# A change to a kernel

A Trainium2 kernel in raw Bass. Each change is traced through the code before it is run; then its result is given, and at the end why.

## The kernel

This version passes the check below. Parts that the changes do not touch are left out, as marked.

~~~python
import concourse.bass as bass
from concourse import mybir
from concourse.bass import ds
from contextlib import ExitStack
F32, I32, U32 = mybir.dt.float32, mybir.dt.int32, mybir.dt.uint32
ALU, ACT, AX = mybir.AluOpType, mybir.ActivationFunctionType, mybir.AxisListType
P = 128
NODES, D = 3125, 256
EDGES = 53125
NT = 26
ROWS = NT * P
FULL = NODES // P
REST = NODES - FULL * P
ET = 416
U = 16
H = U // 2
# ... lines 17 to 22 stand in the diff
    def sb(name, shape, dt=F32):
        return stack.enter_context(nc.sbuf_tensor(g.tag + name, shape, dt))
    g.x = sb("x_nodes", [P, NT, D])
    g.xn = sb("xn_nodes", [P, NT, D])
    g.acc = sb("edge_sums", [P, NT, D])
    g.acct = sb("edge_sums_turned", [P, 2, ROWS])
    g.deg = sb("in_degree", [P, NT])
    g.srcc = sb("src_cols", [P, ET + H], I32)
    g.dstc = sb("dst_cols", [P, ET], I32)
    g.local = sb("dst_local", [P, ET + 8])
    g.window = sb("dst_window", [1, ET], I32)
    g.ident = sb("identity", [P, P])
    g.iota = sb("iota_row", [P, 2 * P])
    g.ones = sb("ones", [P, P])
    g.node_id = sb("node_id", [P, NT])
    g.eps = sb("eps", [P, 1])
# ... lines 39 to 44 stand in the diff
        sem = lambda n: nc.alloc_semaphore(g.tag + n)
        x_cleared, x_loaded, idx_loaded = sem("x_cleared"), sem("x_loaded"), sem("idx_loaded")
        consts, ident0, win = sem("consts"), sem("ident_cleared"), sem("win_ready")
        win_sum, step = sem("win_sum"), sem("window_step")
        wi = stack.enter_context(nc.sbuf_tensor(g.tag + "window_tile", [1, ET], I32))
        df = stack.enter_context(nc.sbuf_tensor(g.tag + "dst_f", [P, ET], F32))
        block = stack.enter_context(nc.Block(g.tag + "load_graph"))
        @block.sync
        def _(sp):
            sp.dma_start(g.dstc[:, :], a.dst_cols).then_inc(idx_loaded, 16)
            sp.dma_start(g.srcc[:, 0:ET], a.src_cols).then_inc(idx_loaded, 16)
            sp.wait_ge(x_cleared, 1)
            sp.dma_start(g.x[:, 0:FULL, :], a.x[0:FULL * P, :].rearrange("(t p) d -> p t d", p=P)).then_inc(x_loaded, 16)
            sp.dma_start(g.x[0:REST, FULL, :], a.x[FULL * P:NODES, :]).then_inc(x_loaded, 16)
            sp.wait_ge(x_loaded, 32)
# ... lines 60 to 70 left out
        def _(dve):
# ... lines 72 to 82 left out
            nc.vector.tensor_tensor(g.local[:, 0:ET], df[:, :], g.ps[0][:, 0:ET], ALU.subtract).then_inc(step, 1)
            dve.wait_ge(step, 3)
        @block.tensor
        def _(pe):
# ... lines 87 to 92 stand in the diff
        stat, aggr, root, inv, normed, stored = (sem("ln_" + n) for n in ("stat", "aggr", "root", "inv", "normed", "stored"))
        block = stack.enter_context(nc.Block(g.tag + "layer_norm"))
        @block.vector
# ... lines 96 to 108 left out
        def _(act):
            act.wait_ge(aggr, NT)
            nc.scalar.activation(g.rstd[:, :], g.mv[:, :, 1], ACT.Sqrt, bias=g.eps[:, 0:1]).then_inc(root, 1)
# ... lines 112 to 136 left out
def turn_sums(nc, g, name, chunks, den_t=None, den=None):
    with ExitStack() as stack:
        turned, back = nc.alloc_semaphore(g.tag + name + "_turned"), [nc.alloc_semaphore(g.tag + name + f"_back{k}") for k in range(2)]
        block = stack.enter_context(nc.Block(g.tag + name + "_turn_sums"))
        W, acc = chunks * P, g.acc[:, :, :].rearrange("p t d -> p (t d)")
# ... lines 142 to 169 left out
def sum_edges(nc, g, table, width, count_degree=False, name="sum", meanwhile=None):
    chunks = width // P
    with ExitStack() as stack:
        sem = lambda n: nc.alloc_semaphore(g.tag + name + n)
        sb = lambda n, s, d=F32: stack.enter_context(nc.sbuf_tensor(g.tag + name + n, s, d))
        gathered = [sem(f"gathered{u}") for u in range(U)]
        copied, hot, summed, added, cleared, claimed = sem("idx_copied"), sem("hot_ready"), sem("tile_summed"), sem("tile_added"), sem("acc_cleared"), sem("slot_claimed")
        idx, rows, onehot = sb("gather_idx", [P, U], I32), sb("gathered_rows", [P, U, width]), sb("onehot", [P, 4, P])
# ... lines 178 to 181 left out
            def _(pool):
                gather_sources(nc, g, pool, table, rows, idx, copied, summed, claimed, gathered)
            @block.scalar
            def _(act):
                with nc.scalar.Fori(0, ET // U) as i:
                    copy_indices(nc, g, act, i, idx, copied, summed)
            @block.sync
            def _(sp):
                if meanwhile is not None:
                    meanwhile(sp)
# ... lines 192 to 234 left out
                def _(pe):
                    for t in range(NT):
                        last = nc.tensor.matmul(g.ps[0][:, t:t + 1], deg_row[0:1, t * P:(t + 1) * P], g.ones[0:1, 0:1], start=True, stop=True)
                    last.then_inc(turned, 1)
                @block.vector
                def _(dve):
                    dve.wait_ge(turned, 1)
                    nc.vector.tensor_copy(g.deg[:, :], g.ps[0][:, 0:NT]).then_inc(placed, 1)
                    dve.wait_ge(placed, 1)
    turn_sums(nc, g, name, chunks)
def project(nc, g, name, weights, bias, width, stage, finish, chunks=2, meanwhile=None):
    K = len(weights)
    with ExitStack() as stack:
        sem = lambda n: nc.alloc_semaphore(g.tag + name + n)
        staged = [sem(f"_staged{k}") for k in range(K)]
        turned, lhs_ready, product, used = sem("_turned"), sem("_lhs_ready"), sem("_product"), sem("_used")
        rows = stack.enter_context(nc.sbuf_tensor(g.tag + name + "_rows", [P, 2, K, chunks * P], F32))
        lhs = stack.enter_context(nc.sbuf_tensor(g.tag + name + "_lhs", [P, 2, K * chunks * P], F32))
        block = stack.enter_context(nc.Block(g.tag + name))
# ... lines 254 to 259 left out
        def _(sp):
            if meanwhile is not None:
                meanwhile(sp)
        @block.gpsimd
        def _(pool):
            if any(who == "pool" for who, f in stage):
                with nc.gpsimd.Fori(0, NT // 2) as i:
                    for s in range(2):
                        staging(pool, "pool", 2 * i + s, s)
# ... lines 269 to 328 left out
        loaded = nc.alloc_semaphore(g.tag + name + "_loaded")
        block = stack.enter_context(nc.Block(g.tag + name + "_load"))
        @block.sync
        def _(sp):
            for dst, src in pairs:
                sp.dma_start(dst, src).then_inc(loaded, 16)
            sp.wait_ge(loaded, 16 * len(pairs))
def loads(nc, g, name, pairs):
    loaded = nc.alloc_semaphore(g.tag + name + "_loaded")
    def run(sp):
        for dst, src in pairs:
            sp.dma_start(dst, src).then_inc(loaded, 16)
        sp.wait_ge(loaded, 16 * len(pairs))
    return run
def rows_in(w, c=P):
    return w.rearrange("(c p) n -> p c n", p=c)
def across(v):
    return v.rearrange("(o n) -> o n", o=1).to_broadcast([P, v.shape[0]])
def layer0_gnn(nc, g, a, table):
    with ExitStack() as stack:
        sb = lambda n, s: stack.enter_context(nc.sbuf_tensor(g.tag + n, s, F32))
        w_self, w_neigh, b_self, inv = sb("w_self", [P, 2, D]), sb("w_neigh", [P, 2, D]), sb("b_self", [1, D]), sb("inv_deg", [P, NT])
        layer_norm(nc, g, table, loads(nc, g, "l0g", [(w_self[:, :, :], rows_in(a.l0g_w_self_t)), (w_neigh[:, :, :], rows_in(a.l0g_w_neigh_t)),
                                                      (b_self[:, :], a.l0g_b_self)]))
        layer0_sums(nc, g, table)
        layer0_products(nc, g, w_self, w_neigh, b_self, inv)
def layer0_sums(nc, g, table):
# ... lines 356 to 369 stand in the diff
    with ExitStack() as s2:
        step = nc.alloc_semaphore(g.tag + "inv_step")
        block = s2.enter_context(nc.Block(g.tag + "inv_degree"))
        @block.vector
        def _(dve):
            nc.vector.tensor_scalar(inv[:, :], g.deg[:, :], 1.0, None, ALU.max).then_inc(step, 1)
            dve.wait_ge(step, 1)
            nc.vector.reciprocal(inv[:, :], inv[:, :]).then_inc(step, 1)
            dve.wait_ge(step, 2)
# ... lines 379 to 382 left out
def turn_nodes(nc, g, xnt):
    with ExitStack() as stack:
        turned, placed = nc.alloc_semaphore(g.tag + "turn_turned"), [nc.alloc_semaphore(g.tag + f"turn_placed{k}") for k in range(2)]
        block = stack.enter_context(nc.Block(g.tag + "turn_nodes"))
        placing = lambda t: (xnt[:, :, t * P:(t + 1) * P], g.ps[t % 4][:, 0:D].rearrange("p (c n) -> p c n", c=2))
        @block.tensor
        def _(pe):
            for t in range(NT):
                if t >= 4:
                    pe.wait_ge(placed[t % 2], (t - 4) // 2 + 1)
                nc.tensor.transpose(g.ps[t % 4][:, 0:P], g.xn[:, t, 0:P], g.ident[:, :])
                nc.tensor.transpose(g.ps[t % 4][:, P:D], g.xn[:, t, P:D], g.ident[:, :]).then_inc(turned, 1)
        @block.vector
        def _(dve):
            for t in range(0, NT, 2):
                dve.wait_ge(turned, t + 1)
                nc.vector.tensor_copy(*placing(t)).then_inc(placed[0], 1)
        @block.scalar
        def _(act):
# ... lines 402 to 407 stand in the diff
def layer0_ffn(nc, g, a, table):
    scratch = nc.dram_tensor("score_scratch", (ROWS,), F32).ap()
    with ExitStack() as stack:
        sb = lambda n, s: stack.enter_context(nc.sbuf_tensor(g.tag + n, s, F32))
        wr, br = sb("wr_rows", [P, D]), sb("br", [P, 1])
        w1, b1, w2, b2 = sb("l0_w1", [P, 2, H0]), sb("l0_b1", [P, H0 // P]), sb("l0_w2", [P, H0 // P, D]), sb("l0_b2", [1, D])
# ... lines 414 to 417 left out
        G = 2 * P
        NF = H0 // P
        with ExitStack() as s2:
            sem = lambda n: nc.alloc_semaphore(g.tag + "mod_" + n)
            ranked, selected, hidden, active, summed, used, passed = (sem(n) for n in
                ("ranked", "selected", "hidden", "active", "summed", "used", "passed"))
            above, ahead, same = (s2.enter_context(nc.sbuf_tensor(g.tag + n, [P, NT], F32)) for n in ("above", "ahead", "same"))
            junk = s2.enter_context(nc.sbuf_tensor(g.tag + "rank_junk", [P, 3, ROWS], F32))
            before = s2.enter_context(nc.sbuf_tensor(g.tag + "before", [P, P], F32))
            dot, scored, turned_scores, copied, stored, across_in = (sem(n) for n in ("dot", "scored", "turned_scores", "scores_copied", "scores_stored", "scores_across"))
            prod, score_rows = (s2.enter_context(nc.sbuf_tensor(g.tag + n, s, F32)) for n, s in (("router_prod", [P, 4, D]), ("score_rows", [NT, P])))
            ht = s2.enter_context(nc.sbuf_tensor(g.tag + "hidden_t", [P, NF, G], F32))
            block = s2.enter_context(nc.Block(g.tag + "mod_ffn"))
            @block.gpsimd
            def _(pool):
                nc.gpsimd.affine_select(out=before[:, :], in_=g.ones[:, :], compare_op=ALU.is_gt, fill=0.0, base=0,
# ... lines 434 to 439 stand in the diff
                sp.dma_start(scratch.rearrange("(t p) -> t p", p=P), score_rows[:, :]).then_inc(stored, 16)
                sp.wait_ge(stored, 16)
                sp.dma_start(srow[:, :], across(scratch)).then_inc(across_in, 16)
# ... lines 443 to 479 left out
            def _(dve):
# ... lines 481 to 517 left out
                nc.vector.scalar_tensor_tensor(out=gate[:, :], in0=above[:, :], scalar=float(KEEP), in1=scores[:, :],
                                               op0=ALU.is_lt, op1=ALU.mult).then_inc(selected, 1)
                dve.wait_ge(selected, 3)
                dve.wait_ge(passed, NT + 1)
                dve.wait_ge(used, NT + 2)
                with nc.vector.Fori(0, NT) as t:
# ... lines 524 to 530 stand in the diff
CT = ET // CH
CE = CT * P
AW = HEADS + D + HEADS
def layer1_gnn(nc, g, a, table):
    htable = nc.dram_tensor("gat_rows", (ROWS, D), F32).ap()
    stable = nc.dram_tensor("gat_source_scores", (ROWS, HEADS), F32).ap()
    with ExitStack() as stack:
        sb = lambda n, s, d=F32: stack.enter_context(nc.sbuf_tensor(g.tag + n, s, d))
# ... lines 539 to 543 left out
        with ExitStack() as s2:
            bias = s2.enter_context(nc.sbuf_tensor(g.tag + "bias", [P, D], F32))
            load_weights(nc, g, "gat_bias", [(bias[:, :], across(a.l1g_bias))])
            step = nc.alloc_semaphore(g.tag + "out_step")
# ... lines 548 to 566 left out
        sb = lambda n, s, d=F32: stack.enter_context(nc.sbuf_tensor(g.tag + n, s, d))
        wt, w, acol, blockd = sb("w_t", [P, 2, AW]), sb("w", [P, 2, D]), sb("a_cols", [P, 4]), sb("a_blocks", [P, 2, 2 * HEADS])
        hs = sb("h_nodes", [P, NT, AW])
# ... lines 570 to 615 left out
            def _(sp):
                sp.dma_start(htable.rearrange("(t p) d -> p t d", p=P), hs[:, :, HEADS:HEADS + D]).then_inc(stored, 16)
                sp.dma_start(stable.rearrange("(t p) d -> p t d", p=P), hs[:, :, 0:HEADS]).then_inc(stored, 16)
                sp.wait_ge(stored, 32)
# ... lines 620 to 622 left out
    parts = nc.dram_tensor("attr_parts", (3, 3 * ET * P), BF16).ap()
    w_parts = nc.dram_tensor("edge_w_parts", (3, 4, D), BF16).ap()
    with ExitStack() as stack:
        sb = lambda n, s, d=F32: stack.enter_context(nc.sbuf_tensor(g.tag + "x_" + n, s, d))
        step, loaded, stored, placed = (nc.alloc_semaphore(g.tag + "x_" + n) for n in ("step", "loaded", "stored", "placed"))
        n = 3 * ET
        attr, rest, split = sb("attr", [P, n]), sb("rest", [P, n]), sb("split", [P, 3, n], BF16)
        w_rest, w_split = sb("w_rest", [4, D]), sb("w_split", [4, 3, D], BF16)
        block = stack.enter_context(nc.Block(g.tag + "split_encoding"))
# ... lines 632 to 662 left out
        sem = lambda n: nc.alloc_semaphore(g.tag + "s_" + n)
        gathered = [sem(f"gathered{u}") for u in range(U)]
        attrs = [sem(f"attrs{q}") for q in range(PARTS)]
        copied, claimed, hot, looked, encoded, relued, based, mixed, reduced = (sem(n) for n in (
            "idx_copied", "claimed", "hot", "looked_up", "encoded", "relued", "based", "mixed", "reduced"))
        sb = lambda n, s, d=F32: stack.enter_context(nc.sbuf_tensor(g.tag + "s_" + n, s, d))
        idx, rows = sb("idx", [P, U], I32), sb("rows", [P, U, HEADS])
# ... lines 670 to 673 left out
        block = stack.enter_context(nc.Block(g.tag + "edge_scores"))
        hflat = hs[:, :, :].rearrange("p t d -> p (t d)")
        @block.gpsimd
        def _(pool):
            gather_sources(nc, g, pool, stable, rows, idx, copied, based, claimed, gathered)
# ... lines 679 to 771 left out
def edge_softmax(nc, g, a, alpha):
# ... lines 773 to 775 left out
    with ExitStack() as stack:
        sem = lambda n: nc.alloc_semaphore(g.tag + "m_" + n)
        sb = lambda n, s, d=F32: stack.enter_context(nc.sbuf_tensor(g.tag + n, s, d))
        dst_loaded, turned, placed, step, diff, ends, wide, expd, back, home = (sem(n) for n in (
            "dst", "turned", "placed", "step", "diff", "ends", "wide", "exp", "back", "home"))
# ... lines 781 to 785 left out
        dist, same, before = sb("dist", [P, P], I32), sb("same_head", [P, P], I32), sb("chunk_mask", [P, 2, P])
        cand, cand2, carry, same_f, dist_f = sb("cand", [P, 2, P]), sb("cand2", [P, 2, P]), sb("carry", [P, 2]), sb("same_f", [P, P]), sb("dist_f", [P, P])
        block = stack.enter_context(nc.Block(g.tag + "edge_softmax"))
        groups = [(q, min(4, CT - q)) for q in range(0, CT, 4)]
        @block.sync
        def _(sp):
            for c in range(CH):
                sp.dma_start(dst[c * HEADS:(c + 1) * HEADS, :],
                             a.dst_row[c * CE:c * CE + CE + 2].rearrange("(o n) -> o n", o=1).to_broadcast([HEADS, CE + 2])).then_inc(dst_loaded, 16)
# ... lines 795 to 800 stand in the diff
            for k, (q, m) in enumerate(groups):
                if k >= 4:
                    pe.wait_ge(placed, k - 3)
                for i in range(m):
                    last = nc.tensor.transpose(g.ps[k % 4][:, i * P:(i + 1) * P], ordered[:, q + i, :], g.ident[:, :])
# ... lines 806 to 884 left out
        sem = lambda n: nc.alloc_semaphore(g.tag + "w_" + n)
        gathered = [sem(f"gathered{u}") for u in range(U)]
        copied, claimed, weighed, weights, summed, added, cleared = (sem(n) for n in (
            "idx_copied", "claimed", "weighed", "weights", "summed", "added", "cleared"))
        negated, far, hot = sem("negated"), sem("far"), sem("hot")
        sb = lambda n, s, d=F32: stack.enter_context(nc.sbuf_tensor(g.tag + "w_" + n, s, d))
        idx, rows = sb("idx", [P, U], I32), sb("rows", [P, U, D])
# ... lines 892 to 897 left out
            def _(pool):
                gather_sources(nc, g, pool, htable, rows, idx, copied, weighed, claimed, gathered)
# ... lines 900 to 972 left out
        sem = lambda n: nc.alloc_semaphore(g.tag + name + n)
        sb = lambda n, s, d=F32: stack.enter_context(nc.sbuf_tensor(g.tag + name + n, s, d))
        step, masks, counted, shifted, expd, zeroed, zero = (sem(n) for n in (
            "_step", "_masks", "_counted", "_shifted", "_exp", "_zeroed", "_zero"))
        wide = [P, NT, E]
        rev, valid, number, upto = sb("_rev", [P, E]), sb("_valid", [P, NT]), sb("_number", [P, NT]), sb("_upto", [P, P])
        best, first = [sb(f"_best{k}", [P, NT]) for k in range(2)], sb("_first", [P, NT])
        pick = [sb(f"_pick{k}", wide) for k in range(picks)]
        tmp, rest, every, cum, totals, incl = sb("_tmp", wide), sb("_rest", wide), sb("_every", wide), sb("_cum", wide), sb("_totals", wide), sb("_incl", wide)
# ... lines 982 to 984 left out
        block = stack.enter_context(nc.Block(g.tag + name))
        per_node = lambda v: v[:, :].unsqueeze(2).to_broadcast(wide)
# ... lines 987 to 1007 left out
        def _(pe):
            pe.wait_ge(counted, 1)
            nc.tensor.matmul(g.ps[0][:, 0:NT * E], upto[:, :], every[:, :, :].rearrange("p t e -> p (t e)"), start=True, stop=True)
            nc.tensor.matmul(g.ps[1][:, 0:NT * E], g.ones[:, :], every[:, :, :].rearrange("p t e -> p (t e)"), start=True, stop=True).then_inc(counted, 1)
        @block.scalar
        def _(act):
            act.wait_ge(shifted, 1)
            if picks == 1:
                nc.scalar.activation(expt[:, :, :], tmp[:, :, :], ACT.Exp).then_inc(expd, 1)
            else:
                nc.scalar.activation(z[:, :], z[:, :], ACT.Exp).then_inc(expd, 1)
# ... lines 1019 to 1098 left out
    sb = lambda n, s, d=F32: stack.enter_context(nc.sbuf_tensor(g.tag + name + n, s, d))
    r.weight, r.read, r.write = sb("_weight", [P, picks, NT]), sb("_read", [P, picks, NT], I32), sb("_write", [P, picks, NT], I32)
    r.expert, r.spare, r.rows = sb("_expert", [1, rows // P], I32), rows, rows
# ... lines 1102 to 1117 left out
        block = stack.enter_context(nc.Block(g.tag + name + "_send"))
        @block.gpsimd
        def _(pool):
            send(nc, pool, r, picks, src, sent)
            pool.wait_ge(sent, 16 * NT * picks)
def collect_rows(nc, g, name, r, picks, out, guard=False):
    S, G = 8, 4
    with ExitStack() as stack:
        sem = lambda n: nc.alloc_semaphore(g.tag + name + n)
        back = [sem(f"_back{s}") for s in range(S)]
        used = sem("_used")
        rows = stack.enter_context(nc.sbuf_tensor(g.tag + name + "_back_rows", [P, S, D], F32))
        block = stack.enter_context(nc.Block(g.tag + name + "_collect"))
        order = [(t, k) for t in range(NT) for k in range(picks)]
        @block.gpsimd
        def _(pool):
            for n, (t, k) in enumerate(order):
                if n >= S:
                    pool.wait_ge(used, n - S + 1)
                nc.gpsimd.indirect_dma_start(
                    rows[:, n % S, :], None, r.result,
                    bass.IndirectOffsetOnAxis(ap=r.read[:, k, t:t + 1].bitcast(U32), axis=0)).then_inc(back[n % S], 16)
# ... lines 1140 to 1181 left out
def layer1_ffn(nc, g, a, table):
    with ExitStack() as stack:
        sb = lambda n, s, d=F32: stack.enter_context(nc.sbuf_tensor(g.tag + n, s, d))
# ... lines 1185 to 1192 left out
        with ExitStack() as s2:
# ... lines 1194 to 1283 left out
            def _(dve):
                dve.sem_inc(copied, 2)
                dve.sem_inc(freed, 2)
                with nc.vector.Fori(0, E // 2) as i:
                    for s in range(2):
                        dve.wait_ge(freed, 2 * i + s + 1)
                        for n in range(NR):
                            dve.wait_ge(product, NR * (2 * i + s) + n + 2 * NR + 1)
                            nc.vector.tensor_copy(y[:, s, n, :], g.ps[6 + n % 2][:, 0:D]).then_inc(copied, 1)
# ... lines 1293 to 1298 stand in the diff
                        pool.wait_ge(copied, NR * (e + 1) + 2)
                        pool.dma_start(r.result[ds(e * SLOTS, SLOTS), :].rearrange("(r p) d -> p r d", p=P), y[:, s, :, :]).then_inc(stored[s], 16)
                        pool.wait_ge(stored[s], 16 * (i + 1))
# ... lines 1302 to 1306 left out
def norm_again(nc, g, gamma, beta, out):
    with ExitStack() as stack:
        sem = lambda n: nc.alloc_semaphore(g.tag + "again_" + n)
        stat, aggr, root, inv, normed, scaled = (sem(n) for n in ("stat", "aggr", "root", "inv", "normed", "scaled"))
# ... lines 1311 to 1331 left out
        def _(act):
            act.wait_ge(aggr, NT)
            nc.scalar.activation(g.rstd[:, :], g.mv[:, :, 1], ACT.Sqrt, bias=g.eps[:, 0:1]).then_inc(root, 1)
# ... lines 1335 to 1377 left out
            def _(sp):
                with nc.sync.Fori(0, T2 // 2) as i:
                    for s in range(2):
                        sp.wait_ge(turned, 2 * i + s + 1)
                        sp.dma_start(rows[:, s, :], r.sorted[ds((2 * i + s) * P, P), :]).then_inc(loaded[s], 16)
# ... lines 1383 to 1487 left out
            def _(pool):
                store_tiles(nc, pool, T2 // 2, r.result, y, copied, stored, freed)
# ... lines 1490 to 1516 left out
                def _(sp):
                    experts_in(sp)
# ... lines 1519 to 1547 left out
                def _(dve):
                    dve.sem_inc(used, 2)
                    with nc.vector.Fori(0, ROWS // G) as i:
                        for s in range(2):
                            dve.wait_ge(product, 2 * i + s + 3)
                            nc.vector.tensor_copy(logits[:, ds(2 * i + s, 1), :], g.ps[4 + s][:, 0:E]).then_inc(used, 1)
# ... lines 1554 to 1564 left out
            def _(sp):
                with nc.sync.Fori(0, T3 // 2) as i:
                    sp.wait_ge(turned, i + 1)
                    sp.dma_start(rows[:, :, :], r.sorted[ds(2 * i * P, 2 * P), :].rearrange("(r p) d -> p r d", p=P)).then_inc(loaded, 16)
# ... lines 1569 to 1640 left out
            def _(pool):
                store_tiles(nc, pool, T3 // 2, r.result, y, copied, stored, freed)
# ... lines 1643 to 1654 left out
def split_nodes(nc, g, parts):
    with ExitStack() as stack:
        sem = lambda n: nc.alloc_semaphore(g.tag + "p_" + n)
# ... lines 1658 to 1677 left out
def scatter_edges(nc, g, a, tables):
    with ExitStack() as stack:
        sem = lambda n: nc.alloc_semaphore(g.tag + "s_" + n)
        sb = lambda n, s, d=F32: stack.enter_context(nc.sbuf_tensor(g.tag + "s_" + n, s, d))
        weights, srcf = sb("weights", [P, ET + 8]), sb("srcf", [P, ET + 8])
        loaded = [sem(f"loaded{q}") for q in range(PARTS)]
        scattered = [sem(f"scattered{k}") for k in range(TABLES)]
        prep, weights_in, hot, looked, placed, mixed, summed, ready, claimed, counted, step, chosen, retired = (sem(n) for n in (
            "prep", "weights_in", "hot", "looked", "placed", "mixed", "summed", "ready", "claimed", "counted", "step", "chosen", "retired"))
# ... lines 1687 to 1693 stand in the diff
        def _(sp):
            sp.dma_start(weights[:, 0:ET], a.edge_weight_cols).then_inc(weights_in, 16)
# ... lines 1696 to 1702 left out
        def _(pool):
# ... lines 1704 to 1706 left out
            def round(i):
                first = isinstance(i, int)
# ... lines 1709 to 1834 left out
        def _(sp):
            for k in range(TABLES):
                if k >= 3:
                    sp.wait_ge(added, k - 2)
                sp.dma_start(dst[k][:, :, :], tables[k][0:ROWS, :].rearrange("(t p) d -> p t d", p=P)).then_inc(loaded[k], 16)
# ... lines 1840 to 1848 left out
def layer2_gnn(nc, g, a, table):
    with ExitStack() as stack:
# ... lines 1851 to 1856 left out
        with ExitStack() as s2:
            step = nc.alloc_semaphore(g.tag + "bias_step")
            block = s2.enter_context(nc.Block(g.tag + "bias"))
            @block.vector
            def _(dve):
                nc.vector.tensor_tensor(bias[:, 2, :], bias[:, 0, :], bias[:, 1, :], ALU.add).then_inc(step, 1)
                dve.wait_ge(step, 1)
# ... lines 1864 to 1867 left out
C3 = 128
def node_steps(nc, g, name, steps, table=None, rows=None):
    with ExitStack() as stack:
        step, stored = nc.alloc_semaphore(g.tag + name + "_step"), nc.alloc_semaphore(g.tag + name + "_stored")
        block = stack.enter_context(nc.Block(g.tag + name))
        @block.vector
        def _(dve):
            for n, s in enumerate(steps):
                s().then_inc(step, 1)
                dve.wait_ge(step, n + 1)
        @block.sync
        def _(sp):
            if table is not None:
# ... lines 1881 to 1924 stand in the diff
        block = stack.enter_context(nc.Block("store_out"))
        @block.sync
        def _(sp):
            sp.dma_start(out[0:FULL * P, :].rearrange("(t p) d -> p t d", p=P), src[:, 0:FULL, :]).then_inc(stored, 16)
            sp.dma_start(out[FULL * P:NODES, :], src[0:REST, FULL, :]).then_inc(stored, 16)
            sp.wait_ge(stored, 32)
def build(nc, a, out, stages):
    g = Core()
    g.tag = ""
    with ExitStack() as stack:
# ... lines 1935 to 1940 stand in the diff
            s(nc, g, a, table)
            nc.clear_and_free_semaphores(nc.allocated_since(held))
            nc.all_engine_barrier()
        store_out(nc, g, g.x, out)
def _layout(inputs):
# ... lines 1946 to 1952 left out
    one = lambda u: n(u.reshape(1, -1))
# ... lines 1954 to 1990 left out
~~~

## The check

Each version is built for the chip and then run in the instruction-level simulator with its race detector on. The run must end, and the outputs must be finite and agree with the reference within bounds. A version can fail by a data race, a semaphore race, a deadlock, NaN or inf, wrong values, a read of memory that it has not written, or a refusal by the build. The simulator fills memory that was never written with NaN and refuses most reads of bytes that still belong to an earlier tile.

## Change 1, to the kernel above

~~~diff
--- before.py
+++ after.py
@@ -17,6 +17,12 @@
 Q = 4
 PARTS = U // Q
 EPS = 1e-5
+BF16 = mybir.dt.bfloat16
+ST = 25
+SRC = ST * P
+BANKS = 7
+CELLS = BANKS * 512
+TC = ET // 4
 class Core:
     pass
 def tensors(nc, g, stack):
@@ -39,6 +45,10 @@
     g.stats = sb("ln_stats", [P, NT, 6])
     g.mv = sb("ln_mean_var", [P, NT, 2])
     g.rstd = sb("ln_rstd", [P, NT])
+    g.first_dst = sb("first_dst", [TC, 4])
+    g.cell, g.repeats = sb("count_cell", [P, ET], I32), sb("repeats", [P, ET], BF16)
+    g.counts = nc.dram_tensor("edge_counts", (SRC * CELLS, 1), BF16).ap()
+    g.counts_in = nc.alloc_semaphore("counts_in")
     g.ps = [stack.enter_context(nc.psum_tensor(f"bank{b}", [P, 512], F32)) for b in range(8)]
 def load_graph(nc, g, a):
     with ExitStack() as stack:
@@ -87,6 +97,87 @@
             pe.wait_ge(win, 1)
             pe.wait_ge(consts, 7)
             nc.tensor.matmul(g.ps[0][:, 0:ET], g.ones[0:1, :], df[0:1, :], start=True, stop=True).then_inc(win_sum, 1)
+def count_cells(nc, g, a):
+    key_rows = nc.dram_tensor("key_rows", (ET * P,), F32).ap()
+    C = 32
+    with ExitStack() as stack:
+        sem = lambda n: nc.alloc_semaphore("cells_" + n)
+        sb = lambda n, s, d=F32: stack.enter_context(nc.sbuf_tensor("cells_" + n, s, d))
+        rows_in, row_key, stored, matched, counted, step, numbered, last_seen = (sem(n) for n in (
+            "rows_in", "row_key", "stored", "matched", "counted", "step", "numbered", "last_seen"))
+        spread = [sem(f"spread{k}") for k in range(2)]
+        ri, rf = sb("rows_i", [TC, 2, 4 * P], I32), sb("rows_f", [TC, 2, 4 * P])
+        across_key, same = sb("across_key", [P, 2, C, P]), sb("same", [P, 2, C, P], BF16)
+        one, pick_last = sb("one", [P, 1], BF16), sb("pick_last", [P, P])
+        srcf, dstf, key, own, shared = (sb(n, [P, ET]) for n in ("srcf", "dstf", "key", "own", "shared"))
+        block = stack.enter_context(nc.Block("count_cells"))
+        @block.sync
+        def _(sp):
+            edges = a.dst_row[1:1 + ET * P]
+            sp.dma_start(ri[:, 0, :], a.src_row.rearrange("(k n) -> k n", n=4 * P)).then_inc(rows_in, 16)
+            sp.dma_start(ri[:, 1, :], edges.rearrange("(k n) -> k n", n=4 * P)).then_inc(rows_in, 16)
+            sp.wait_ge(row_key, 3)
+            sp.dma_start(key_rows.rearrange("(k n) -> k n", n=4 * P), rf[:, 1, :]).then_inc(stored, 16)
+            sp.wait_ge(stored, 16)
+            for c in range(ET // C):
+                if c >= 2:
+                    sp.wait_ge(matched, c - 1)
+                sp.dma_start(across_key[:, c % 2, :, :].rearrange("p t n -> p (t n)"), across(key_rows[c * C * P:(c + 1) * C * P])).then_inc(spread[c % 2], 16)
+        @block.gpsimd
+        def _(pool):
+            nc.gpsimd.iota(own[:, :], [[1, ET]], base=NODES, channel_multiplier=0, allow_small_or_imprecise_dtypes=True).then_inc(numbered, 1)
+        @block.tensor
+        def _(pe):
+            pe.wait_ge(step, 4)
+            nc.tensor.matmul(g.ps[1][:, 0:ET], pick_last[:, :], dstf[:, :], start=True, stop=True).then_inc(last_seen, 1)
+            for c in range(ET // C):
+                pe.wait_ge(matched, c + 1)
+                for t in range(C):
+                    last = nc.tensor.matmul(g.ps[0][:, c * C + t:c * C + t + 1], same[:, c % 2, t, :], one[:, 0:1], start=True, stop=True)
+                last.then_inc(counted, 1)
+        @block.vector
+        def _(dve):
+            nc.vector.memset(one[:, :], 1.0).then_inc(step, 1)
+            nc.vector.tensor_copy(pick_last[:, :], g.ident[:, P - 1:P].to_broadcast([P, P])).then_inc(step, 1)
+            nc.vector.tensor_copy(srcf[:, :], g.srcc[:, 0:ET]).then_inc(step, 1)
+            nc.vector.tensor_copy(dstf[:, :], g.dstc[:, :]).then_inc(step, 1)
+            dve.wait_ge(step, 4)
+            nc.vector.scalar_tensor_tensor(out=key[:, :], in0=dstf[:, :], scalar=4096.0, in1=srcf[:, :], op0=ALU.mult, op1=ALU.add).then_inc(step, 1)
+            dve.wait_ge(rows_in, 32)
+            for k in range(2):
+                nc.vector.tensor_copy(rf[:, k, :], ri[:, k, :]).then_inc(row_key, 1)
+            dve.wait_ge(row_key, 2)
+            nc.vector.scalar_tensor_tensor(out=rf[:, 1, :], in0=rf[:, 1, :], scalar=4096.0, in1=rf[:, 0, :], op0=ALU.mult, op1=ALU.add).then_inc(row_key, 1)
+            nc.vector.tensor_copy(g.first_dst[:, :], ri[:, 1, :].rearrange("k (c n) -> k c n", c=4)[:, :, 0]).then_inc(step, 1)
+            nc.vector.memset(shared[:, 0:1], 0.0).then_inc(step, 1)
+            dve.wait_ge(last_seen, 1)
+            nc.vector.tensor_tensor(shared[:, 1:ET], dstf[:, 1:ET], g.ps[1][:, 0:ET - 1], ALU.is_equal).then_inc(step, 1)
+            dve.wait_ge(numbered, 1)
+            nc.vector.tensor_tensor(own[:, :], own[:, :], dstf[:, :], ALU.subtract).then_inc(step, 1)
+            dve.wait_ge(step, 9)
+            nc.vector.tensor_tensor(own[:, :], own[:, :], shared[:, :], ALU.mult).then_inc(step, 1)
+            dve.wait_ge(step, 10)
+            nc.vector.tensor_tensor(own[:, :], own[:, :], dstf[:, :], ALU.add).then_inc(step, 1)
+            dve.wait_ge(step, 11)
+            nc.vector.scalar_tensor_tensor(out=own[:, :], in0=srcf[:, :], scalar=float(CELLS), in1=own[:, :], op0=ALU.mult, op1=ALU.add).then_inc(step, 1)
+            dve.wait_ge(step, 12)
+            nc.vector.tensor_copy(g.cell[:, :], own[:, :]).then_inc(step, 1)
+            for c in range(ET // C):
+                dve.wait_ge(spread[c % 2], 16 * (c // 2 + 1))
+                if c >= 2:
+                    dve.wait_ge(counted, c - 1)
+                nc.vector.tensor_tensor(same[:, c % 2, :, :], across_key[:, c % 2, :, :], key[:, c * C:(c + 1) * C].unsqueeze(2).to_broadcast([P, C, P]),
+                                        ALU.is_equal).then_inc(matched, 1)
+            dve.wait_ge(counted, ET // C)
+            nc.vector.scalar_tensor_tensor(out=g.repeats[:, :], in0=dstf[:, :], scalar=float(NODES), in1=g.ps[0][:, 0:ET],
+                                           op0=ALU.is_lt, op1=ALU.mult).then_inc(step, 1)
+            dve.wait_ge(step, 14)
+def place_counts(nc, g, pool, lo, hi):
+    for t in range(lo, hi):
+        if t % 32 == 0 and t >= 64:
+            pool.wait_ge(g.counts_in, 16 * (t - 32))
+        nc.gpsimd.indirect_dma_start(g.counts, bass.IndirectOffsetOnAxis(ap=g.cell[:, t:t + 1].bitcast(U32), axis=0),
+                                     g.repeats[:, t:t + 1], None).then_inc(g.counts_in, 16)
 def layer_norm(nc, g, table, meanwhile=None):
     with ExitStack() as stack:
         sem = lambda n: nc.alloc_semaphore(g.tag + n)
@@ -356,14 +447,19 @@
     g.tables = source_tables(nc)
     with ExitStack() as stack:
         zeros = stack.enter_context(nc.sbuf_tensor(g.tag + "zeros", [P, 4 * D], F32))
+        no_edges, no_counts = stack.enter_context(nc.sbuf_tensor(g.tag + "no_edges", [P, CELLS], BF16)), nc.alloc_semaphore(g.tag + "no_counts")
         zero, zeroed = nc.alloc_semaphore(g.tag + "zero"), nc.alloc_semaphore(g.tag + "zeroed")
         def meanwhile(sp):
-            sp.wait_ge(zero, 1)
+            sp.wait_ge(zero, 2)
+            for k in range(ST):
+                sp.dma_start(g.counts[k * P * CELLS:(k + 1) * P * CELLS, :].rearrange("(p n) o -> p (n o)", p=P), no_edges[:, :]).then_inc(no_counts, 16)
             clear_tables(nc, g, sp, zeros, g.tables, zeroed)
+            sp.wait_ge(no_counts, 16 * ST)
         with ExitStack() as s2:
             block = s2.enter_context(nc.Block(g.tag + "zeros"))
             @block.vector
             def _(dve):
+                nc.vector.memset(no_edges[:, :], 0.0).then_inc(zero, 1)
                 nc.vector.memset(zeros[:, :], 0.0).then_inc(zero, 1)
         sum_edges(nc, g, table, D, count_degree=True, meanwhile=meanwhile)
 def layer0_products(nc, g, w_self, w_neigh, b_self, inv):
@@ -402,6 +498,7 @@
             for t in range(1, NT, 2):
                 act.wait_ge(turned, t + 1)
                 nc.scalar.activation(*placing(t), ACT.Copy).then_inc(placed[1], 1)
+PLACED = (160, 224)
 KEEP = max(1, int(0.5 * NODES)) - 1
 H0 = 1024
 NEG = -3.0e38
@@ -434,6 +531,7 @@
                                         pattern=[[-1, P]], channel_multiplier=1).then_inc(passed, 1)
                 with nc.gpsimd.Fori(0, NT) as t:
                     nc.gpsimd.tensor_tensor(g.x[:, ds(t, 1), :], g.x[:, ds(t, 1), :], g.xn[:, ds(t, 1), :], ALU.add).then_inc(passed, 1)
+                place_counts(nc, g, pool, 0, PLACED[0])
             @block.sync
             def _(sp):
                 sp.wait_ge(copied, 1)
@@ -524,7 +622,6 @@
                     nc.vector.scalar_tensor_tensor(out=g.x[:, ds(t, 1), :], in0=g.acc[:, ds(t, 1), :], scalar=gate[:, ds(t, 1)],
                                                    in1=g.x[:, ds(t, 1), :], op0=ALU.mult, op1=ALU.add)
 HEADS, HD = 8, 32
-BF16 = mybir.dt.bfloat16
 ENC = 3 * 3 * 3 + 3
 SLOPE = 0.2
 CH = 16
@@ -795,6 +892,7 @@
         @block.gpsimd
         def _(pool):
             nc.gpsimd.iota(dist[:, :], [[-1, P]], base=0, channel_multiplier=1).then_inc(diff, 1)
+            place_counts(nc, g, pool, PLACED[0], PLACED[1])
         @block.tensor
         def _(pe):
             pe.wait_ge(ends, 1)
@@ -1293,6 +1391,7 @@
             @block.gpsimd
             def _(pool):
                 send(nc, pool, r, 1, g.xn, sent)
+                place_counts(nc, g, pool, PLACED[1], ET)
                 with nc.gpsimd.Fori(0, E // 2) as i:
                     for s in range(2):
                         e = 2 * i + s
@@ -1687,7 +1786,7 @@
         src, dst = sb("src_across", [P, PARTS, Q * P], I32), sb("dst_across", [P, PARTS, Q * P], I32)
         idx, count, spare, away, lower, junk = sb("idx", [P, U], I32), sb("count", [P, Q]), sb("spare", [P, 1]), sb("away", [P, Q]), sb("lower", [P, P]), sb("junk", [P, Q, P])
         onehot_t, mix, parts = sb("onehot_t", [P, 4, 2, P], BF16), sb("mix", [P, 4, P]), sb("xn_parts", [P, 3, NT * D], BF16)
-        found, rows = sb("found", [P, 4, D]), sb("rows", [P, U, D])
+        found, rows = sb("found", [P, 4, D]), g.acct[:, :, :].rearrange("p c n -> p (c n)")[:, 0:U * D].rearrange("p (u d) -> p u d", d=D)
         split_nodes(nc, g, parts)
         block = stack.enter_context(nc.Block(g.tag + "scatter_edges"))
         @block.sync
@@ -1881,44 +1980,202 @@
                 sp.wait_ge(step, len(steps))
                 sp.dma_start(table.rearrange("(t p) d -> p t d", p=P), rows).then_inc(stored, 16)
                 sp.wait_ge(stored, 16)
+def split_rows(nc, g, name, rows, parts):
+    with ExitStack() as stack:
+        cut, left = nc.alloc_semaphore(g.tag + name + "_cut"), nc.alloc_semaphore(g.tag + name + "_left")
+        rest = stack.enter_context(nc.sbuf_tensor(g.tag + name + "_rest", [P, ST // 5, 5 * C3], F32))
+        block = stack.enter_context(nc.Block(g.tag + name))
+        N, n = ST // 5, 5 * C3
+        at = lambda k, c: parts[:, k, c * n:(c + 1) * n]
+        @block.scalar
+        def _(act):
+            for c in range(N):
+                nc.scalar.activation(at(0, c), rows[:, c * n:(c + 1) * n], ACT.Copy).then_inc(cut, 1)
+            for c in range(N):
+                act.wait_ge(left, c + 1)
+                nc.scalar.activation(at(1, c), rest[:, c, :], ACT.Copy).then_inc(cut, 1)
+        @block.vector
+        def _(dve):
+            for c in range(N):
+                dve.wait_ge(cut, c + 1)
+                nc.vector.tensor_tensor(rest[:, c, :], rows[:, c * n:(c + 1) * n], at(0, c), ALU.subtract).then_inc(left, 1)
+            for c in range(N):
+                dve.wait_ge(cut, N + c + 1)
+                nc.vector.tensor_tensor(at(2, c), rest[:, c, :], at(1, c), ALU.subtract).then_inc(left, 1)
+            dve.wait_ge(left, 2 * N)
+def count_products(nc, g, name, parts, owners, out, own=None, ready=None, before=None, beside=None):
+    S = 5
+    with ExitStack() as stack:
+        sem = lambda n: nc.alloc_semaphore(g.tag + name + n)
+        sb = lambda n, s, d=F32: stack.enter_context(nc.sbuf_tensor(g.tag + name + n, s, d))
+        loaded = [sem(f"_loaded{k}") for k in range(S)]
+        used, lifted, turned, cut, left, done, out_ready = (sem(n) for n in (
+            "_used", "_lifted", "_turned", "_cut", "_left", "_done", "_out_ready"))
+        counts, extra = sb("_counts", [P, S, CELLS], BF16), sb("_extra", [P, ET])
+        extra_parts, extra_rest = sb("_extra_parts", [TC, 3, 4 * C3], BF16), sb("_extra_rest", [TC, 4 * C3])
+        block = stack.enter_context(nc.Block(g.tag + name))
+        room = lambda b: min(512, SRC - 512 * b)
+        width = lambda b: 512 if b < BANKS - 1 else NODES - 512 * (BANKS - 1)
+        @block.sync
+        def _(sp):
+            sp.wait_ge(g.counts_in, 16 * ET)
+            for s in range(ST):
+                if s >= S:
+                    sp.wait_ge(used, s - S + 1)
+                sp.dma_start(counts[:, s % S, :], g.counts[s * P * CELLS:(s + 1) * P * CELLS, :].rearrange("(p n) o -> p (n o)", p=P)).then_inc(loaded[s % S], 16)
+        @block.tensor
+        def _(pe):
+            for s in range(ST):
+                pe.wait_ge(loaded[s % S], 16 * (s // S + 1))
+                for k in range(3):
+                    for b in range(BANKS):
+                        last = nc.tensor.matmul(g.ps[b][:, :], parts[:, k, s * P:(s + 1) * P], counts[:, s % S, b * 512:(b + 1) * 512],
+                                                start=(s == 0 and k == 0), stop=(s == ST - 1 and k == 2))
+                last.then_inc(used, 1)
+            if own is not None:
+                for s in range(ST):
+                    w = min(P, NODES - s * P)
+                    for k in range(3):
+                        nc.tensor.matmul(g.ps[s // 4][:, s % 4 * P:s % 4 * P + w], parts[:, k, s * P:(s + 1) * P], own[:, 0:w], start=False, stop=True)
+            pe.wait_ge(lifted, 1)
+            for c in range(4):
+                last = nc.tensor.transpose(g.ps[7][0:TC, c * P:(c + 1) * P], extra[:, c * TC:(c + 1) * TC], g.ident[:, :])
+            last.then_inc(turned, 1)
+            if ready is not None:
+                pe.wait_ge(ready, 4)
+            for k in range(3):
+                if k < 2:
+                    pe.wait_ge(cut, k + 1)
+                else:
+                    pe.wait_ge(left, 2)
+                for b in range(BANKS):
+                    for c in range(4):
+                        last = nc.tensor.matmul(g.ps[b][:, 0:width(b)], extra_parts[:, k, c * C3:(c + 1) * C3], owners[:, c, b * 512:b * 512 + width(b)],
+                                                start=False, stop=True)
+                    if k == 2:
+                        last.then_inc(done, 1)
+        @block.scalar
+        def _(act):
+            first = NODES - 512 * (BANKS - 1)
+            act.wait_ge(used, ST)
+            nc.scalar.activation(extra[:, :].rearrange("p (c k) -> p k c", c=4), g.ps[BANKS - 1][:, first:first + ET].rearrange("p (k c) -> p k c", c=4), ACT.Copy).then_inc(lifted, 1)
+            act.wait_ge(turned, 1)
+            nc.scalar.activation(extra_parts[:, 0, :], g.ps[7][0:TC, :], ACT.Copy).then_inc(cut, 1)
+            act.wait_ge(left, 1)
+            nc.scalar.activation(extra_parts[:, 1, :], extra_rest[:, :], ACT.Copy).then_inc(cut, 1)
+            for b in range(0, BANKS, 2):
+                act.wait_ge(done, b + 1)
+                nc.scalar.activation(out[:, b * 512:b * 512 + room(b)], g.ps[b][:, 0:room(b)], ACT.Copy).then_inc(out_ready, 1)
+        @block.gpsimd
+        def _(pool):
+            if beside is not None:
+                beside(pool)
+        @block.vector
+        def _(dve):
+            if before is not None:
+                before(dve)
+            dve.wait_ge(turned, 1)
+            dve.wait_ge(cut, 1)
+            nc.vector.tensor_tensor(extra_rest[:, :], g.ps[7][0:TC, :], extra_parts[:, 0, :], ALU.subtract).then_inc(left, 1)
+            dve.wait_ge(cut, 2)
+            nc.vector.tensor_tensor(extra_parts[:, 2, :], extra_rest[:, :], extra_parts[:, 1, :], ALU.subtract).then_inc(left, 1)
+            for b in range(1, BANKS, 2):
+                dve.wait_ge(done, b + 1)
+                nc.vector.tensor_copy(out[:, b * 512:b * 512 + room(b)], g.ps[b][:, 0:room(b)]).then_inc(out_ready, 1)
+def hidden_rows(nc, g, out, hs, dinv2, shift):
+    with ExitStack() as stack:
+        sem = lambda n: nc.alloc_semaphore(g.tag + "mid_" + n)
+        turned, added, scaled, shifted, relued = (sem(n) for n in ("turned", "added", "scaled", "shifted", "relued"))
+        block = stack.enter_context(nc.Block(g.tag + "hidden_rows"))
+        span = lambda b: (4 * b * C3, min(4 * b + 4, ST) * C3)
+        @block.tensor
+        def _(pe):
+            for t in range(ST):
+                last = nc.tensor.transpose(g.ps[t // 4][:, t % 4 * P:(t % 4 + 1) * P], out[:, t * P:(t + 1) * P], g.ident[:, :])
+                if t % 4 == 3 or t == ST - 1:
+                    last.then_inc(turned, 1)
+        @block.scalar
+        def _(act):
+            for b in range(BANKS):
+                lo, hi = span(b)
+                act.wait_ge(shifted, b + 1)
+                nc.scalar.activation(hs[:, lo:hi], hs[:, lo:hi], ACT.Relu).then_inc(relued, 1)
+            act.wait_ge(relued, BANKS)
+        @block.vector
+        def _(dve):
+            for b in range(BANKS):
+                lo, hi = span(b)
+                n, v = (hi - lo) // C3, hs[:, lo:hi]
+                dve.wait_ge(turned, b + 1)
+                nc.vector.tensor_tensor(v, v, g.ps[b][:, 0:hi - lo], ALU.add).then_inc(added, 1)
+                dve.wait_ge(added, b + 1)
+                per_node = dinv2[:, 4 * b:4 * b + n].unsqueeze(2).to_broadcast([P, n, C3])
+                nc.vector.tensor_tensor(v.rearrange("p (t d) -> p t d", d=C3), v.rearrange("p (t d) -> p t d", d=C3), per_node, ALU.mult).then_inc(scaled, 1)
+                dve.wait_ge(scaled, b + 1)
+                nc.vector.tensor_tensor(v, v, shift[:, lo:hi], ALU.add).then_inc(shifted, 1)
 def layer3_gnn(nc, g, a, table):
-    htable = nc.dram_tensor("gcn_rows", (ROWS, C3), F32).ap()
-    htable2 = nc.dram_tensor("gcn_rows2", (ROWS, C3), F32).ap()
-    with ExitStack() as stack:
-        sb = lambda n, s: stack.enter_context(nc.sbuf_tensor(g.tag + n, s, F32))
-        w1, w2, b1, b2 = sb("w1", [P, 2, C3]), sb("w2", [P, 1, D]), sb("b1", [P, C3]), sb("b2", [1, D])
-        dinv, hs = sb("dinv", [P, NT]), sb("hs", [P, NT, C3])
-        layer_norm(nc, g, None, loads(nc, g, "l3g", [(w1[:, :, :], rows_in(a.l3g_w1)), (w2[:, 0, :], a.l3g_w2), (b1[:, :], across(a.l3g_b1)), (b2[:, :], a.l3g_b2)]))
+    with ExitStack() as stack:
+        sb = lambda n, s, d=F32: stack.enter_context(nc.sbuf_tensor(g.tag + n, s, d))
+        w1, w2, b1, b2 = sb("w1", [P, 2, C3]), sb("w2", [P, D]), sb("b1", [P, C3]), sb("b2", [P, D])
+        dinv, dinv2, own = sb("dinv", [P, NT]), sb("dinv2", [P, NT]), sb("own", [P, P], BF16)
+        owners, parts = sb("owners", [TC, 4, SRC], BF16), sb("parts", [P, 3, ST * C3], BF16)
+        nodes, hs = g.acct[:, 0, 0:SRC], g.acct[:, 1, :]
+        sums = g.acc[:, :, :].rearrange("p t d -> p (t d)")
+        out, shift = sums[:, 0:SRC], sums[:, ROWS:ROWS + SRC]
+        layer_norm(nc, g, None, loads(nc, g, "l3g", [(w1[:, :, :], rows_in(a.l3g_w1)), (w2[:, :], a.l3g_w2), (b1[:, :], across(a.l3g_b1)), (b2[:, :], a.l3g_b2.to_broadcast([P, D]))]))
         with ExitStack() as s2:
-            step = nc.alloc_semaphore(g.tag + "dinv_step")
+            step, rooted, listed = nc.alloc_semaphore(g.tag + "dinv_step"), nc.alloc_semaphore(g.tag + "dinv_rooted"), nc.alloc_semaphore(g.tag + "dinv_listed")
             block = s2.enter_context(nc.Block(g.tag + "dinv"))
+            @block.gpsimd
+            def _(pool):
+                nc.gpsimd.iota(nodes, [[1, SRC]], base=0, channel_multiplier=0, allow_small_or_imprecise_dtypes=True).then_inc(listed, 1)
+                pool.wait_ge(listed, 1)
             @block.scalar
             def _(act):
-                nc.scalar.activation(dinv[:, :], g.deg[:, :], ACT.Sqrt, bias=g.ones[:, 0:1]).then_inc(step, 1)
+                nc.scalar.activation(dinv[:, :], g.deg[:, :], ACT.Sqrt, bias=g.ones[:, 0:1]).then_inc(rooted, 1)
             @block.vector
             def _(dve):
-                dve.wait_ge(step, 1)
+                nc.vector.tensor_copy(own[:, :], g.ident[:, :]).then_inc(step, 1)
+                dve.wait_ge(rooted, 1)
                 nc.vector.reciprocal(dinv[:, :], dinv[:, :]).then_inc(step, 1)
                 dve.wait_ge(step, 2)
-        wide = [P, NT, C3]
-        acc = g.acc[:, :, :].rearrange("p t d -> p (t d)")[:, 0:NT * C3].rearrange("p (t d) -> p t d", d=C3)
-        dw = dinv[:, :].unsqueeze(2).to_broadcast(wide)
-        tt = lambda out, x, y, op: (lambda: nc.vector.tensor_tensor(out, x, y, op))
+                nc.vector.tensor_tensor(dinv2[:, :], dinv[:, :], dinv[:, :], ALU.mult).then_inc(step, 1)
+                dve.wait_ge(step, 3)
         project(nc, g, "gcn1", [w1], None, C3,
                 [("pool", lambda out, t: nc.gpsimd.tensor_copy(out, g.xn[:, ds(t, 1), :]))],
-                lambda dve, bank, t, s: nc.vector.tensor_scalar(hs[:, ds(t, 1), :], bank, dinv[:, ds(t, 1)], None, ALU.mult))
-        node_steps(nc, g, "gcn_rows", [], htable, hs[:, :, :])
-        sum_edges(nc, g, htable, C3, name="gcn_sum1")
-        node_steps(nc, g, "gcn_mid", [
-            tt(acc, acc, hs[:, :, :], ALU.add), tt(acc, acc, dw, ALU.mult),
-            tt(acc, acc, b1[:, :].unsqueeze(1).to_broadcast(wide), ALU.add),
-            lambda: nc.vector.tensor_scalar(acc, acc, 0.0, None, ALU.max),
-            tt(hs[:, :, :], acc, dw, ALU.mult)], htable2, hs[:, :, :])
-        sum_edges(nc, g, htable2, C3, name="gcn_sum2")
-        node_steps(nc, g, "gcn_end", [tt(acc, acc, hs[:, :, :], ALU.add), tt(hs[:, :, :], acc, dw, ALU.mult)])
-        project(nc, g, "gcn2", [w2], b2[0:1, :], D,
-                [("pool", lambda out, t: nc.gpsimd.tensor_copy(out, hs[:, ds(t, 1), :]))],
-                lambda dve, bank, t, s: nc.vector.tensor_tensor(g.x[:, ds(t, 1), :], g.x[:, ds(t, 1), :], bank, ALU.add), chunks=1)
+                lambda dve, bank, t, s: nc.vector.tensor_scalar(hs[:, ds(t * C3, C3)], bank, dinv[:, ds(t, 1)], None, ALU.mult))
+        split_rows(nc, g, "split1", hs, parts)
+        ready, biased = nc.alloc_semaphore(g.tag + "owners_ready"), nc.alloc_semaphore(g.tag + "biased")
+        def before(dve):
+            for c in range(4):
+                nc.vector.tensor_scalar(owners[:, c, :], nodes[0:TC, :], g.first_dst[:, c:c + 1], None, ALU.is_equal).then_inc(ready, 1)
+            nc.vector.tensor_tensor(shift.rearrange("p (t d) -> p t d", d=C3), b1[:, :].unsqueeze(1).to_broadcast([P, ST, C3]),
+                                    dinv[:, 0:ST].unsqueeze(2).to_broadcast([P, ST, C3]), ALU.mult).then_inc(ready, 1)
+            dve.wait_ge(ready, 5)
+        def beside(pool):
+            for t in range(ST):
+                nc.gpsimd.tensor_tensor(g.x[:, t, :], g.x[:, t, :], b2[:, :], ALU.add).then_inc(biased, 1)
+            pool.wait_ge(biased, ST)
+        count_products(nc, g, "gcn_sum1", parts, owners, out, ready=ready, before=before, beside=beside)
+        hidden_rows(nc, g, out, hs, dinv2, shift)
+        split_rows(nc, g, "split2", hs, parts)
+        count_products(nc, g, "gcn_sum2", parts, owners, out, own=own)
+        with ExitStack() as s2:
+            product, placed = nc.alloc_semaphore(g.tag + "end_product"), nc.alloc_semaphore(g.tag + "end_placed")
+            block = s2.enter_context(nc.Block(g.tag + "gcn_end"))
+            @block.tensor
+            def _(pe):
+                for t in range(ST):
+                    if t >= 8:
+                        pe.wait_ge(placed, t - 7)
+                    nc.tensor.matmul(g.ps[t % 8][:, 0:D], out[:, t * P:(t + 1) * P], w2[:, :], start=True, stop=True).then_inc(product, 1)
+            @block.vector
+            def _(dve):
+                for t in range(ST):
+                    dve.wait_ge(product, t + 1)
+                    nc.vector.scalar_tensor_tensor(out=g.x[:, t, :], in0=g.ps[t % 8][:, 0:D], scalar=dinv[:, t:t + 1], in1=g.x[:, t, :],
+                                                   op0=ALU.mult, op1=ALU.add).then_inc(placed, 1)
+                dve.wait_ge(placed, ST)
 def store_out(nc, g, src, out):
     with ExitStack() as stack:
         stored = nc.alloc_semaphore("out_stored")
@@ -1935,6 +2192,7 @@
         tensors(nc, g, stack)
         table = nc.dram_tensor("xn_rows", (ROWS, D), F32).ap()
         load_graph(nc, g, a)
+        count_cells(nc, g, a)
         for s in stages:
             g.tag = s.__name__ + "_"
             held = nc.snapshot_sems()
~~~

### Trace

1. The hunks in order.
 - Constants ST, SRC, BANKS, CELLS and TC are added, and BF16 moves up.
 - `tensors` gains first_dst, cell, repeats, the DRAM tensor edge_counts and the semaphore counts_in.
 - `count_cells` (banks 0 and 1) and `place_counts` are new.
 - `layer0_sums` clears the counts from no_edges.
 - Three Pool blocks call `place_counts` over 0..160, 160..224 and 224..416.
 - `scatter_edges` takes `rows` from g.acct.
 - Layer 3 becomes split_rows, count_products, hidden_rows and gcn_end, on banks 0 to 7.
 - `build` calls count_cells.

2. count_cells, DVE order. `step` counts four setup writes, key 5, first_dst 6, the shared column 7, the comparison 8, own minus dst 9, then 10, 11, 12, cell 13 and repeats 14. Each wait (4, 9, 10, 11, 12, 14) names the last producer. `rf` is cast under row_key 1 and 2 and combined as 3, and SP waits for 3 before the store. These match.

3. count_cells, chunks. ET/C = 13.
 - Chunks 0 and 1 load freely. Chunk 2 waits matched 1, so across_key slot 0 is free, and its earlier DMA has landed because DVE waited spread[0] 16.
 - Chunk 12 waits matched 11, and DVE waits spread[0] 112 and counted 11.
 - PE waits matched c+1. `same[k, t, m]` summed over k gives the number of edges in tile t with the key of edge m, which is at most 128 and exact in bf16.
 - Each one-column matmul has start=True. That clears bits and no data, and each column is one group.
 - DVE reads bank 0 only after counted 13. Its bank 1 read follows last_seen, while PE writes bank 0. No bank is shared.

4. Are the indices exact and unique? The largest cell for a real edge is 3124*3584 + 3540, about 11.2 million, below 2^24. The key is dst*4096 + src, also below 2^24 for dst up to 3327. A destination continued from the previous tile gets column 3125 + t, and otherwise its own column, so two tiles never write one real cell. Repeated indices inside one DMA carry the same count, so whichever write lands gives the right value. Pad edges write 0; their values are in `_layout`, which is left out.

5. Clearing. DVE raises `zero` to 2 in the zeros block. SP stores 25 slabs of 128*3584 elements, which is exactly SRC*CELLS, and waits 400 on no_counts. Scatters begin only in layer0_ffn, so no clear can overtake a scatter.

6. place_counts. At t=64 Pool waits for 16*32 = 512 with 64 DMAs issued. The Trainium skill's DMA page says a partial total over several DMAs in flight does not tell which have landed. Does anything rely on which? Nothing is reused: cell and repeats are persistent and each t has its own column. The wait only throttles the queue. The later waits, up to t=384 for 5632, are alike. The consumer waits `16 * ET` = 6656, the full total. counts_in is allocated before `held`, so no stage clears it. The data is safe, but whether the semaphore rule objects to a threshold that different increments can meet stays open as a risk.

7. scatter_edges. rows needs 16*256 = 4096 of the 6656 elements of acct. The diff's source lines show acct elsewhere as `nodes` and `hs` in layer 3. Most of the scatter body is left out, so no conflict is shown.

8. Space in layer 3, in bytes.
 - Four large buffers: 106496. Small persistent ones: 12428. Together 118924.
 - Layer tensors: 4048 + 25600 + 19200 = 48848, giving 167772.
 - count_products: 35840 + 1664 + 3072 + 2048 = 42624, giving 210396.
 - Padding to 32 bytes adds about 200. The limit is about 208 KiB, so it fits by about 2.2 KiB.

9. split_rows. N=5, n=640, covering 3200 columns. ACT writes at(0,c), DVE waits cut c+1 and writes rest; ACT waits left c+1 and writes at(1,c); DVE waits cut 5+c+1. The last trip waits for 10. The pieces are complete and ordered.

10. count_products, main loop. Slot s%5 is reloaded after used s-4, and loaded[s%5] is waited at 16*(s//5+1). With s=24 that is slot 4 and 80. start is set only for s=0, k=0, once per bank; banks 0..6 take 75 products each. Output is 128 features by 512 columns, one bank.

11. The tail. ACT lifts bank 6 columns 53..468, 416 columns, permuted to (c k). Transposes put [104,128] blocks in bank 7. ACT reads bank 7 first, and DVE waits cut 1, so they do not meet there. extra_parts 0, 1 and 2 are guarded by cut 1, cut 2 and left 2. owners wait ready 4, filled after the listed iota. The last bank uses width 53, leaving the extra columns untouched. Copies of bank b wait done b+1, when PE has moved on.

12. Second call, with `own`. After used 25, PE goes straight into own products, while ACT reads bank 6 under the same value. Do they meet? Own product s=24 writes bank 6 columns 0..52, disjoint from 53..468. The Trainium skill's PSUM page makes the same bank and quadrant collide regardless of columns. No semaphore orders these two. However, 72 products of 128 columns on banks 0..5 come first, about 4 us at 55 ns each, against roughly 0.5 us for the ACT read of 416 elements. In time they do not overlap; by ordering alone the pair is exposed.

13. hidden_rows. (out + hs)*dinv2 + b1*dinv, then Relu, equals dinv times the wanted hidden row. Each bank is read after PE leaves it, and each in-place step waits for the previous. Node columns 3125..3199 hold finite leftovers, multiplied by zero count rows later.

14. gcn_end. t=8 waits placed 1 before reusing bank 0, and t=24 waits 17. x receives b2 once in `beside`, then the product scaled by dinv. Tile 25 is never stored.

15. Weighing. Arithmetic, slot reuse and space close. Two exposures remain: the partial threshold in counts_in, which guards no data, and bank 6 in the second product call. The latter is the riskiest new access; its bytes are disjoint and the six banks of own products ahead of it keep the accesses apart in time. A pass is forecast with moderate confidence; the bank pair would be the likelier failure.

Verdict before the run: it passes the check (chance of passing: 60 in 100).

### Result

The version failed with a semaphore race.

~~~text
SemaphoreRace: Pool (I-2442) waits for semaphore $100 counts_in >= 512, which can be met by Pool (I-2250) (incremented it to 16), Pool (I-2253) (incremented it to 32), Pool (I-2256) (incremented it to 48), Pool (I-2259) (incremented it to 64), Pool (I-2262) (incremented it to 80), Pool (I-2265) (incremented it to 96), Pool (I-2268) (incremented it to 112), Pool (I-2271) (incremented it to 128), Pool (I-2274) (incremented it to 144), Pool (I-2277) (incremented it to 160), Pool (I-2280) (incremented it to 176), Pool (I-2283) (incremented it to 192), Pool (I-2286) (incremented it to 208), Pool (I-2289) (incremented it to 224), Pool (I-2292) (incremented it to 240), Pool (I-2295) (incremented it to 256), Pool (I-2298) (incremented it to 272), Pool (I-2301) (incremented it to 288), Pool (I-2304) (incremented it to 304), Pool (I-2307) (incremented it to 320), Pool (I-2310) (incremented it to 3
~~~

## Trying a fix

Step 6 left this open. Pool I-2442, waiting for `counts_in >= 512`, is the `t = 64` wait in `place_counts`; I-2250 onwards, in a list cut short, are its scatters. The threshold must count every scatter issued: `16 * t`, here 1024, needing no second semaphore.

~~~diff
--- before.py
+++ after.py
@@ -176,5 +176,5 @@
     for t in range(lo, hi):
         if t % 32 == 0 and t >= 64:
-            pool.wait_ge(g.counts_in, 16 * (t - 32))
+            pool.wait_ge(g.counts_in, 16 * t)
         nc.gpsimd.indirect_dma_start(g.counts, bass.IndirectOffsetOnAxis(ap=g.cell[:, t:t + 1].bitcast(U32), axis=0),
                                      g.repeats[:, t:t + 1], None).then_inc(g.counts_in, 16)
~~~

With `16 * t`, each wait from `t = 64` to `t = 384` needs every earlier increment, and later scatters are issued only after it. The thresholds continue across the ranges starting at 160 and 224, and `16 * ET` stays the final total. No space is added and no deadlock arises, since Pool has already issued what it awaits. The unordered bank 6 pair of step 12 and the unexercised layer 3 code remain the main risks. Chance of passing: 77 in 100.

The patched version stopped with an error in the simulator.

~~~text
RuntimeError: I-14485: start=False matmul into bank0 outside an open accumulation group in that PSUM bank (none started, already stopped, or the data belongs to another group): missing start=True?
~~~

### A second try, on top of the first

The first fault is gone; one that it hid now shows. In `gcn_sum1`, where `own` is None, the main loop closes bank 0 with `stop` at `s == 24`, `k == 2`. The first tail product then adds `extra_parts` into it with `start=False`, outside any open group. Each tail product, and in `gcn_sum2` each `own` product, closes again with `stop=True`. One group running from the first main product to the last tail product would cure this. Bank 6 is also read midway, by the lift into `extra`. Giving its 128 node columns a group in bank 7 lets bank 6 close before that read and then take the transposes, so nothing reads an open group. It also parts the bank 6 pair of step 12.

~~~diff
--- before.py
+++ after.py
@@ -2016,5 +2016,5 @@
         block = stack.enter_context(nc.Block(g.tag + name))
         room = lambda b: min(512, SRC - 512 * b)
-        width = lambda b: 512 if b < BANKS - 1 else NODES - 512 * (BANKS - 1)
+        bank = lambda b: g.ps[b if b < BANKS - 1 else 7]
         @block.sync
         def _(sp):
@@ -2030,6 +2030,8 @@
                 for k in range(3):
                     for b in range(BANKS):
-                        last = nc.tensor.matmul(g.ps[b][:, :], parts[:, k, s * P:(s + 1) * P], counts[:, s % S, b * 512:(b + 1) * 512],
-                                                start=(s == 0 and k == 0), stop=(s == ST - 1 and k == 2))
+                        nc.tensor.matmul(bank(b)[:, 0:room(b)], parts[:, k, s * P:(s + 1) * P], counts[:, s % S, b * 512:b * 512 + room(b)],
+                                         start=(s == 0 and k == 0), stop=False)
+                    last = nc.tensor.matmul(g.ps[BANKS - 1][:, :], parts[:, k, s * P:(s + 1) * P], counts[:, s % S, (BANKS - 1) * 512:CELLS],
+                                            start=(s == 0 and k == 0), stop=(s == ST - 1 and k == 2))
                 last.then_inc(used, 1)
             if own is not None:
@@ -2037,8 +2039,8 @@
                     w = min(P, NODES - s * P)
                     for k in range(3):
-                        nc.tensor.matmul(g.ps[s // 4][:, s % 4 * P:s % 4 * P + w], parts[:, k, s * P:(s + 1) * P], own[:, 0:w], start=False, stop=True)
+                        nc.tensor.matmul(bank(s // 4)[:, s % 4 * P:s % 4 * P + w], parts[:, k, s * P:(s + 1) * P], own[:, 0:w], start=False, stop=False)
             pe.wait_ge(lifted, 1)
             for c in range(4):
-                last = nc.tensor.transpose(g.ps[7][0:TC, c * P:(c + 1) * P], extra[:, c * TC:(c + 1) * TC], g.ident[:, :])
+                last = nc.tensor.transpose(g.ps[BANKS - 1][0:TC, c * P:(c + 1) * P], extra[:, c * TC:(c + 1) * TC], g.ident[:, :])
             last.then_inc(turned, 1)
             if ready is not None:
@@ -2051,6 +2053,6 @@
                 for b in range(BANKS):
                     for c in range(4):
-                        last = nc.tensor.matmul(g.ps[b][:, 0:width(b)], extra_parts[:, k, c * C3:(c + 1) * C3], owners[:, c, b * 512:b * 512 + width(b)],
-                                                start=False, stop=True)
+                        last = nc.tensor.matmul(bank(b)[:, 0:room(b)], extra_parts[:, k, c * C3:(c + 1) * C3], owners[:, c, b * 512:b * 512 + room(b)],
+                                                start=False, stop=(k == 2 and c == 3))
                     if k == 2:
                         last.then_inc(done, 1)
@@ -2061,10 +2063,10 @@
             nc.scalar.activation(extra[:, :].rearrange("p (c k) -> p k c", c=4), g.ps[BANKS - 1][:, first:first + ET].rearrange("p (k c) -> p k c", c=4), ACT.Copy).then_inc(lifted, 1)
             act.wait_ge(turned, 1)
-            nc.scalar.activation(extra_parts[:, 0, :], g.ps[7][0:TC, :], ACT.Copy).then_inc(cut, 1)
+            nc.scalar.activation(extra_parts[:, 0, :], g.ps[BANKS - 1][0:TC, :], ACT.Copy).then_inc(cut, 1)
             act.wait_ge(left, 1)
             nc.scalar.activation(extra_parts[:, 1, :], extra_rest[:, :], ACT.Copy).then_inc(cut, 1)
             for b in range(0, BANKS, 2):
                 act.wait_ge(done, b + 1)
-                nc.scalar.activation(out[:, b * 512:b * 512 + room(b)], g.ps[b][:, 0:room(b)], ACT.Copy).then_inc(out_ready, 1)
+                nc.scalar.activation(out[:, b * 512:b * 512 + room(b)], bank(b)[:, 0:room(b)], ACT.Copy).then_inc(out_ready, 1)
         @block.gpsimd
         def _(pool):
@@ -2077,5 +2079,5 @@
             dve.wait_ge(turned, 1)
             dve.wait_ge(cut, 1)
-            nc.vector.tensor_tensor(extra_rest[:, :], g.ps[7][0:TC, :], extra_parts[:, 0, :], ALU.subtract).then_inc(left, 1)
+            nc.vector.tensor_tensor(extra_rest[:, :], g.ps[BANKS - 1][0:TC, :], extra_parts[:, 0, :], ALU.subtract).then_inc(left, 1)
             dve.wait_ge(cut, 2)
             nc.vector.tensor_tensor(extra_parts[:, 2, :], extra_rest[:, :], extra_parts[:, 1, :], ALU.subtract).then_inc(left, 1)
~~~

Banks 0 to 5 and 7 each hold one group, opened at `s == 0`, `k == 0` and closed by the last tail product before `done`. Bank 6 closes before `used` reaches 25, and `lifted` frees it for the transposes. The tail now spans 128 columns in bank 7, inside the 3200 of `owners`; those past node 3124 stay finite and unused. No SBUF is added. The rest of layer 3 has still not run, so a later fault remains possible. Chance of passing: 80 in 100.

The patched version passed the check.

The run confirms both repairs together; the patched version was not run on a chip. It cures both faults. What it gives up is overlap: from `t = 64`, each 32-scatter step now drains all earlier scatters, where the change meant to leave 32 in flight. Bank 6's first 128 columns are also computed twice. No run tested the move to bank 7 apart from the later `stop`, so its need is not proven. The first try's "must" holds only while one semaphore carries all the scatters; a semaphore for each group in flight is another way. The columns past node 3124, which the second try calls unused, are read by `hidden_rows` and reach the second product call, where zero count rows multiply them, as step 13 says.

## Why change 1 failed

A wait for a count is safe when each increment that it does not count is ordered after the wait, or after the increments that it counted. Scatters in flight together are neither: nothing orders them across the DMA engines, so a partial total does not tell which have landed. The scatters are new, so no earlier order protected them.

The second rule is the simulator's: as these matmuls are written, a `start=False` one must fall inside a group still open in its bank, and `stop=True` ends it. The Trainium skill's PSUM page says that the last-matmul flag has no observable effect on hardware. There the written-bits set by the main loop would still make the tail add, so the later `stop` by itself only satisfies the simulator's rule.

On a chip the printed data looks safe from the early wait: `g.cell` and `g.repeats` are not rewritten between scatters, and `sp.wait_ge(g.counts_in, 16 * ET)` is already the full total. The early wait only throttles.

The trace in hindsight. Step 6 reached the line, computed 512 against 64 issued DMAs and cited the page, then left the semaphore rule "open as a risk" because the wait guards no data. The check lists a semaphore race apart from a data race. Comparing 512 with the 1024 then issued settled it before the run. Step 15 repeats the error by ranking it below a bank conflict and forecasting a pass.

Step 10 counted 75 products per bank and checked `start`, but did not follow `stop`. Steps 11 and 12 then let the tail and `own` products add to those banks without asking whether a group was still open.

Step 12 found that the `own` products on bank 6 and the ACT read of columns 53 to 468 have nothing ordering them, then dismissed this on estimated times. The PSUM page asks for a semaphore per bank and quadrant, and duration is no order. Neither message named this pair. In the patched version the last `own` products go to bank 7, so the pair no longer shares a bank.

To carry over. When added DMAs share one semaphore and a throttle waits on it, compare each threshold with the total issued by then: a smaller threshold that increments in flight together can meet is a semaphore race in this check even where no data depends on the wait. For each `start=False` matmul written as these are, also check that a `start=True` has opened a group in its bank and that no `stop=True` has closed that group since.
